# A change to a kernel

A Trainium2 kernel in raw Bass. Each change is traced through the code before it is run; then its result is given, and at the end why.

## The inputs

From the reference program:

~~~python
kernel_name = 'mk_decoder_postln_d2_seqx_r8_d26d7b'
~~~

The reference program's inputs, by name, type and shape:

~~~text
x: float32 [8, 256, 256]
ctx_2048: float32 [8, 64, 256]
L0_attn_in_proj_w: float32 [10272, 256]
L0_attn_conv_w: float32 [6144, 1, 4]
L0_attn_conv_b: float32 [6144]
L0_attn_dt_bias: float32 [32]
L0_attn_A_log: float32 [32]
L0_attn_D: float32 [32]
L0_attn_norm_w: float32 [4096]
L0_attn_out_proj_w: float32 [256, 4096]
L0_xattn_Wq: float32 [256, 256]
L0_xattn_bq: float32 [256]
L0_xattn_Wkv: float32 [256, 512]
L0_xattn_bkv: float32 [512]
L0_xattn_Wp: float32 [256, 256]
L0_xattn_bp: float32 [256]
L0_ffn_gate_w: float32 [704, 256]
L0_ffn_up_w: float32 [704, 256]
L0_ffn_down_w: float32 [256, 704]
L0_ffn_gate_s: float32 [704]
L0_ffn_up_s: float32 [704]
L0_ffn_down_s: float32 [256]
L1_attn_w_norm: float32 [256]
L1_attn_w_qkv: float32 [384, 256]
L1_attn_w_out: float32 [256, 256]
L1_xattn_Wq: float32 [256, 256]
L1_xattn_Wk: float32 [256, 256]
L1_xattn_Wv: float32 [256, 256]
L1_ffn_gate_w: float32 [64, 256]
L1_ffn_w_gate_up: float32 [64, 352, 256]
L1_ffn_w_down: float32 [64, 256, 176]
L1_ffn_ws_gate_up: float32 [704, 256]
L1_ffn_ws_down: float32 [256, 352]
~~~

## The kernel

This version passes the check below. Parts that the changes do not touch are left out, as marked.

~~~python
from contextlib import ExitStack
import numpy as np
import concourse.bass as bass
import concourse.mybir as mybir
F32 = mybir.dt.float32
BF16 = mybir.dt.bfloat16
ALU = mybir.AluOpType
ACT = mybir.ActivationFunctionType
AX = mybir.AxisListType
P = 128
E = 256
KE = E // P
B, S = 8, 256
T = B * S
NT = T // P
TPB = S // P
LN_EPS = 1e-5
LEAD = B + 1
H, HP, N, G, CK = 32, 128, 128, 8, 4
I = H * HP
HG = H // G
# ... lines 22 to 25 left out
GH = G // 2
NP = B // 2
class Resident:
    def __init__(self, nc, ctx):
        def sb(name, shape, dt):
            return ctx.enter_context(nc.sbuf_tensor(name, shape, dt))
        self.x = sb("x_rows", [P, NT, E], F32)
        self.xT = sb("x_cols", [P, KE, T], F32)
        self.ident = sb("ident", [P, P], F32)
        self.identb = sb("identb", [P, P], BF16)
        self.ones = sb("ones", [P, P], F32)
        self.norm_sems = [ctx.enter_context(nc.semaphore(f"norm_{name}"))
                          for name in ("varied", "rooted", "normed", "turned", "kept", "stored")]
        self.mhalf = sb("mhalf", [P, TPB * 32], F32)
        self.blank = sb("blank", [P, ROW], F32)
        self.tiles = nc.dram_tensor("moe_tiles", ((TILES + RING) * P, ROW), F32, kind="Internal").ap()
# ... lines 42 to 47 stand in the diff
        def _(pool):
            for one in sems:
                pool.sem_clear(one)
def forget(pool, r):
    for one in r.spent:
        pool.sem_clear(one)
    r.spent.clear()
def setup_stage(nc, a, r):
    with ExitStack() as ctx, ExitStack() as ctx2:
        loaded = ctx.enter_context(nc.semaphore("setup_loaded"))
# ... lines 58 to 61 left out
        def _(sp):
            sp.dma_start(r.xT[:], a["xT"].rearrange("(k p) t -> p k t", p=P)).then_inc(loaded, 16)
# ... lines 64 to 66 left out
        def _(pool):
            pool.memset(r.ident[:], 0.0)
            pool.memset(r.ones[:], 1.0)
# ... lines 70 to 83 left out
def mamba_stage(nc, a, r):
    with ExitStack() as ctx:
        def sb(name, shape, dt=F32):
            return ctx.enter_context(nc.sbuf_tensor(name, shape, dt))
        def sem(name):
            return ctx.enter_context(nc.semaphore(name))
        cum_rows = nc.dram_tensor("cum_rows", (H, T), F32, kind="Internal").ap()
        cb = sb("cb", [P, NP * GH, 2, TRI])
        dtc = sb("dtc", [P, NT, 2 * H])
        mamba_dt(nc, a, r, cum_rows, dtc)
        for half in range(2):
            mamba_bc(nc, a, r, half, cb)
            mamba_heads(nc, a, r, half, cum_rows, dtc, cb)
def mamba_dt(nc, a, r, cum_rows, dtc):
    with ExitStack() as ctx, ExitStack() as ctx2:
        ctx.callback(lambda: clear(nc, sems))
        def sb(name, shape, dt=F32):
            return ctx.enter_context(nc.sbuf_tensor(name, shape, dt))
        sems = []
        def sem(name):
            sems.append(ctx.enter_context(nc.semaphore(name)))
            return sems[-1]
# ... lines 106 to 111 left out
        ones = sb("dt_ones", [H, S])
        ps = [ctx.enter_context(nc.psum_tensor(f"ps_dt{i}", [P, 512], F32)) for i in range(4)]
        pt = [ctx.enter_context(nc.psum_tensor(f"ps_dtt{i}", [P, 8, 2 * H], F32)) for i in range(2)]
        loaded = sem("dt_loaded")
# ... lines 116 to 121 left out
        turned = sem("dt_turned")
# ... lines 123 to 132 left out
        def _(pe):
# ... lines 134 to 143 left out
            mm.then_inc(turned, 1)
# ... lines 145 to 153 left out
        def _(dve):
# ... lines 155 to 172 left out
            dve.wait_ge(turned, 1)
# ... lines 174 to 184 left out
class Pair:
    def __init__(self, g2, at):
        self.pg, self.q = divmod(at, B // 2)
        self.g2, self.g = g2, g2 * 2 + self.pg
        self.n, self.par = g2 * B + at, at % 2
def pair_turns(eng, slot, ahead):
    def turn(g2, at, last):
        g2, at = (g2, at) if at < B else (g2 + 1, at - B)
        return Pair(g2, at)
    def groups(g2, last):
        for at in range(B):
            slot([turn(g2, at + k, last) if not (last and at + k >= B) else None for k in range(ahead + 1)])
# ... lines 197 to 201 left out
def mamba_bc(nc, a, r, half, cb):
    with ExitStack() as ctx, ExitStack() as ctx2:
        ctx.callback(lambda: clear(nc, sems))
        def sb(name, shape, dt=F32):
            return ctx.enter_context(nc.sbuf_tensor(f"b{half}_{name}", shape, dt))
        sems = []
        def sem(name):
            sems.append(ctx.enter_context(nc.semaphore(f"b{half}_{name}")))
            return sems[-1]
# ... lines 211 to 219 left out
        loaded = [sem(f"bc_loaded{i}") for i in range(2)]
        masked = sem("bc_mask")
        projected = sem("bc_projected")
        tapped = sem("bc_tapped")
        convolved = sem("bc_convolved")
        silued = sem("bc_silued")
# ... lines 226 to 230 left out
        def loads(eng, s):
            if s.q == 0:
                eng.wait_ge(loaded[s.pg], (s.g2 + 1) * 32)
        @block.sync
        def _(sp):
            with sp.Fori(0, GH // 2) as g2:
                for pg in range(2):
                    sp.wait_ge(crossed, LEAD + (g2 * 2 + pg - 1) * (B // 2))
                    sp.dma_start(w[pg][:], a["w_bc"][half * GH + g2 * 2 + pg]).then_inc(loaded[pg], 16)
                    sp.dma_start(par[pg][:], a["bc_par"][half * GH + g2 * 2 + pg]).then_inc(loaded[pg], 16)
        @block.gpsimd
        def _(pool):
# ... lines 243 to 248 left out
            def slot(s):
                pool.wait_ge(kept, LEAD + s[0].n + 1)
                for u in range(2):
                    pool.tensor_tensor(rows(s[0], u), rows(s[0], u), mask[:], ALU.mult)
            pair_turns(pool, slot, 0)
        @block.tensor
        def _(pe):
            for sm in (projected, crossed):
                pe.drain().then_inc(sm, LEAD)
            def project(s):
                loads(pe, s)
                pe.wait_ge(convolved, LEAD + (s.n - 1) * BC)
                for c in range(BC):
# ... lines 262 to 264 left out
                    mm.then_inc(projected, 1)
            def cross(s):
                pe.wait_ge(silued, LEAD + (s.n + 1) * BC)
# ... lines 268 to 273 left out
            def slot(s):
                if s[2]:
                    project(s[2])
                if s[0]:
                    cross(s[0])
            pair_turns(pe, slot, AHEAD)
        @block.scalar
        def _(act):
            for sm in (tapped, silued, kept):
                act.drain().then_inc(sm, LEAD)
            def tap(s):
                loads(act, s)
                act.wait_ge(silued, LEAD + (s.n - 1) * BC)
                for c in range(BC):
                    act.wait_ge(projected, LEAD + s.n * BC + c + 1)
                    act.activation(pre[s.par][c][:], ps[s.par][c][:], ACT.Identity,
                                   bias=par[s.pg][:, c, CK:CK + 1], scale=par[s.pg][:, c, CK - 1:CK]).then_inc(tapped, 1)
            def silu(s):
                act.wait_ge(crossed, LEAD + s.n - 1)
                for c in range(BC):
                    act.wait_ge(convolved, LEAD + s.n * BC + c + 1)
                    act.activation(bc[s.par][c][:], pre[s.par][c][:], ACT.Silu).then_inc(silued, 1)
# ... lines 296 to 300 left out
            def slot(s):
                if s[2]:
                    tap(s[2])
                if s[0]:
                    keep(s[0])
                if s[1]:
                    silu(s[1])
            pair_turns(act, slot, AHEAD)
        @block.vector
        def _(dve):
            dve.drain().then_inc(convolved, LEAD)
            def slot(s):
                s = s[0]
                loads(dve, s)
                for c in range(BC):
                    dve.wait_ge(tapped, LEAD + s.n * BC + c + 1)
# ... lines 317 to 343 stand in the diff
        def sb(name, shape, dt=F32):
            return ctx.enter_context(nc.sbuf_tensor(f"h{half}_{name}", shape, dt))
        def psum(name, shape):
            return ctx.enter_context(nc.psum_tensor(f"h{half}_{name}", shape, F32))
        sems = []
        def sem(name):
            sems.append(ctx.enter_context(nc.semaphore(f"h{half}_{name}")))
            return sems[-1]
        XG = 2
        TW = 2 * TPB
        w_in = [sb(f"w{i}", [P, KE, HG, XG, HP], F32) for i in range(2)]
        w_out = [sb(f"wo{i}", [P, HG, E]) for i in range(2)]
        par = [sb(f"par{i}", [P, HG, NPAR]) for i in range(2)]
        dskip = [sb(f"d{i}", [P, HG]) for i in range(2)]
        cumb = [sb(f"cumb{i}", [P, HG, 2, S]) for i in range(2)]
        sel = [sb(f"sel{i}", [P, TW, 2, HG]) for i in range(2)]
        decay = [sb(f"decay{i}", [P, 2, TRI]) for i in range(HG)]
        pre = [sb(f"pre{i}", [P, 2, S]) for i in range(2)]
        xs = [sb(f"xs{i}", [P, 2 * S]) for i in range(HG)]
        gate = [sb(f"gate{i}", [P, 2 * S]) for i in range(HG)]
        halves = sb("halves", [P, HG])
        tz = [sb(f"tz{i}", [P, 2 * S]) for i in range(2)]
        tx = [sb(f"tx{i}", [P, 2 * S]) for i in range(2)]
# ... lines 367 to 374 stand in the diff
        pz = psum("pz", [P, 2 * S])
        pxt = psum("pxt", [P, TW, HP])
        py = psum("py", [P, 2, S])
        po = [psum(f"po{i}", [P, TPB, E]) for i in range(2)]
        pss = psum("pss", [P, 512])
        loaded = [sem(f"loaded{i}") for i in range(2)]
        cums = [sem(f"cums{i}") for i in range(2)]
        scaled = sem("wout_scaled")
        picked = sem("picked")
        argued = sem("argued")
        decayed = sem("decayed")
        projected = sem("projected")
        gprojected = sem("gprojected")
        tapped = sem("tapped")
        gated = sem("gated")
        opened = sem("opened")
        tanhed = sem("tanhed")
        convolved = sem("convolved")
        silued = sem("silued")
        turned = sem("turned")
        weighed = sem("weighed")
        matched = sem("matched")
# ... lines 397 to 628 stand in the diff
    with ExitStack() as ctx:
        def sb(name, shape, dt=F32):
            return ctx.enter_context(nc.sbuf_tensor(f"{tag}_{name}", shape, dt))
        stats = [sb(f"stats{i}", [P, U, 6]) for i in range(2)]
        mv = [sb(f"mv{i}", [P, U, 2]) for i in range(2)]
        rstd = [sb(f"rstd{i}", [P, U]) for i in range(2)]
        pt = [[ctx.enter_context(nc.psum_tensor(f"{tag}_pt{i}{k}", [P, U * P], F32)) for k in range(KE)] for i in range(2)]
        varied, rooted, normed, turned, kept, stored = r.norm_sems
        block = ctx.enter_context(nc.Block())
        TURNS = NT // U
        at = index * TURNS
        @block.vector
        def _(dve):
# ... lines 642 to 650 left out
            for t in range(TURNS):
                if t + 1 < TURNS:
                    moments(t + 1)
                dve.wait_ge(rooted, at + t + 1)
# ... lines 655 to 659 left out
        def _(pool):
            forget(pool, r)
            for t in range(TURNS):
                pool.wait_ge(varied, at + t + 1)
                pool.tensor_tensor(rstd[t % 2][:], mv[t % 2][:, :, 1], r.mhalf[:, 0:U], ALU.pow).then_inc(rooted, 1)
# ... lines 665 to 673 left out
        def _(pe):
            for t in range(TURNS):
# ... lines 676 to 680 left out
                mm.then_inc(turned, 1)
        @block.scalar
        def _(act):
            for t in range(TURNS):
                act.wait_ge(turned, at + t + 1)
# ... lines 686 to 688 left out
XH, XD = 16, E // 16
M = B * 64
KM = M // P
QS = 64
# ... lines 693 to 704 left out
        def sb(name, shape, dt=F32):
            return ctx.enter_context(nc.sbuf_tensor(name, shape, dt))
# ... lines 707 to 714 left out
def xattn0_context(nc, a, r, keysT, vals, wq, wp, bq, bp):
    with ExitStack() as ctx, ExitStack() as ctx2:
        ctx.callback(lambda: clear(nc, sems))
        def sb(name, shape, dt=F32):
            return ctx.enter_context(nc.sbuf_tensor("xc_" + name, shape, dt))
# ... lines 720 to 722 left out
        def sem(name):
            sems.append(ctx.enter_context(nc.semaphore("xc_" + name)))
            return sems[-1]
# ... lines 726 to 731 left out
        parts = sb("parts", [P, KM * XH, QS], BF16)
        ks = sb("ks", [P, KM * XH])
        kr = sb("kr", [P, KM * XH])
        vb = sb("vb", [P, KE, M])
# ... lines 736 to 741 left out
        loaded = sem("loaded")
        multiplied = sem("multiplied")
        split = sem("split")
        turned = sem("turned")
# ... lines 746 to 760 left out
        def _(pe):
# ... lines 762 to 772 left out
            for m in range(KM):
                for h2 in range(XH // 2):
                    at = m * XH + 2 * h2
                    mm = pe.transpose(pt[m][:, h2 * P:(h2 + 1) * P],
                                      parts[:, at:at + 2, :].rearrange("p a c -> p (a c)"), r.identb[:])
            mm.then_inc(turned, 1)
# ... lines 779 to 783 left out
            mm.then_inc(turned, 1)
        @block.vector
        def _(dve):
            dve.wait_ge(loaded, 9 * 16)
            dve.memset(parts[:], 0.0)
# ... lines 789 to 802 left out
            for part in range(3):
                dve.drain()
                dve.tensor_copy(parts[:, :, part * XD:(part + 1) * XD], resh)
                dve.drain()
                if part < 2:
                    dve.tensor_tensor(resh, resh, parts[:, :, part * XD:(part + 1) * XD], ALU.subtract)
            dve.nop().then_inc(split, 1)
            for f in range(KE):
                dve.tensor_scalar(vb[:, f, :], pv[f][:], bv[:, f:f + 1], None, ALU.add)
            dve.drain()
            dve.tensor_reduce(vs[:], vb[:], AX.X, ALU.max, apply_absolute_value=True)
            dve.drain()
            fake_quant_scales(dve, vs[:], vr[:], vs[:], 1.0 / 127, 1.0)
            for f in range(KE):
                dve.tensor_scalar(vb[:, f, :], vb[:, f, :], vr[:, f:f + 1], ROUND, ALU.mult, ALU.add)
                dve.tensor_scalar(wp[:, f, :], wp[:, f, :], vs[:, f:f + 1], None, ALU.mult)
            dve.drain()
            dve.tensor_scalar(vi[:], vb[:], ROUND, None, ALU.subtract).then_inc(split, 1)
            dve.wait_ge(turned, 1)
            for m in range(KM):
                ins = dve.tensor_copy(keysT[:, :, m * P:(m + 1) * P], pt[m][:].rearrange("p (h k) -> p h k", k=P))
# ... lines 824 to 832 stand in the diff
            return ctx.enter_context(nc.sbuf_tensor("xq_" + name, shape, dt))
        def psum(name, shape, dt=F32):
            return ctx.enter_context(nc.psum_tensor("xq_" + name, shape, dt))
        def sem(name):
            r.spent.append(ctx.enter_context(nc.semaphore("xq_" + name)))
            return r.spent[-1]
# ... lines 839 to 859 left out
        po = psum("po", [P, TPB, E])
# ... lines 861 to 875 left out
        scaled = sem("scaled")
        oturned = sem("oturned")
        okept = sem("okept")
        outed = sem("outed")
        added = sem("added")
# ... lines 881 to 916 left out
        def _(pe):
# ... lines 918 to 965 left out
            def oturn(s):
                pe.wait_ge(scaled, s + 1)
# ... lines 968 to 973 left out
            def out(s):
# ... lines 975 to 979 left out
                mm.then_inc(outed, 1)
# ... lines 981 to 1033 left out
        def _(dve):
# ... lines 1035 to 1064 left out
            def normalise(s):
# ... lines 1066 to 1069 left out
                dve.tensor_tensor(o[:].rearrange("p u (h d) -> p (u h) d", d=XD), po[:].rearrange("p u (h d) -> p (u h) d", d=XD),
                                  inv[:, :, None].to_broadcast([P, TH, XD]), ALU.mult).then_inc(scaled, 1)
            def add(s):
                dve.wait_ge(outed, s + 1)
                dve.wait_ge(based, s + 1)
                rows = r.x[:, s * TPB:(s + 1) * TPB, :]
                dve.tensor_tensor(rows, pt[:], rows, ALU.add).then_inc(added, 1)
# ... lines 1077 to 1090 left out
class Batch:
    def __init__(self, b, par):
        self.b, self.par = b, par
def batch_turns(eng, body):
    last = B - 1
# ... lines 1096 to 1102 left out
def ffn0_stage(nc, a, r):
    C = 512
    with ExitStack() as ctx:
        def sb(name, shape, dt=F32):
            return ctx.enter_context(nc.sbuf_tensor("fa_" + name, shape, dt))
        def psum(name, shape, dt=F32):
            return ctx.enter_context(nc.psum_tensor("f0_" + name, shape, dt))
        def sem(name):
            return ctx.enter_context(nc.semaphore("f0_" + name))
# ... lines 1112 to 1118 left out
        pg = [psum(f"pg{i}", [P, C]) for i in range(2)]
        pu = [psum(f"pu{i}", [P, C]) for i in range(2)]
        po = [psum(f"po{i}", [P, 512]) for i in range(2)]
        loaded = sem("loaded")
        scaled = sem("scaled")
        gated = sem("gated")
        silued = sem("silued")
        hidden = sem("hidden")
        outed = sem("outed")
        added = sem("added")
# ... lines 1129 to 1137 left out
        def _(pe):
            pe.drain().then_inc(outed, LEAD)
            pe.wait_ge(loaded, 80)
            with pe.Fori(0, T // C) as c:
                for f in range(FT):
# ... lines 1143 to 1147 left out
                    mm.then_inc(gated, 1)
                pe.wait_ge(hidden, LEAD + FT * c + FT)
                pe.wait_ge(scaled, 1)
                for t in range(C // P):
                    pe.wait_ge(added, LEAD + ((C // P) * c + t - 1 if t >= 2 else (C // P) * c))
# ... lines 1153 to 1165 left out
        def _(dve):
# ... lines 1167 to 1170 left out
            with dve.Fori(0, T // C) as c:
# ... lines 1172 to 1176 left out
                for t in range(C // P):
                    dve.wait_ge(outed, LEAD + (C // P) * c + t + 1)
                    row = r.x[:, bass.ds(c * (C // P) + t, 1), :].rearrange("p a e -> p (a e)")
                    dve.tensor_tensor(row, po[t % 2][:, 0:E], row, ALU.add).then_inc(added, 1)
AH, AKV = 32, 8
AD = E // AH
# ... lines 1183 to 1189 left out
        def sb(name, shape, dt=F32):
            return ctx.enter_context(nc.sbuf_tensor("a1_" + name, shape, dt))
# ... lines 1192 to 1198 left out
        def sb(name, shape, dt=F32):
            return ctx.enter_context(nc.sbuf_tensor("aw_" + name, shape, dt))
        def sem(name):
            return ctx.enter_context(nc.semaphore("aw_" + name))
# ... lines 1203 to 1206 left out
        loaded = sem("loaded")
# ... lines 1208 to 1248 left out
def attn1_tokens(nc, a, r, wqkv, wout, wscale):
    with ExitStack() as ctx:
        def sb(name, shape, dt=F32):
            return ctx.enter_context(nc.sbuf_tensor("at_" + name, shape, dt))
        def psum(name, shape, dt=F32):
            return ctx.enter_context(nc.psum_tensor("at_" + name, shape, dt))
        def sem(name):
            return ctx.enter_context(nc.semaphore("at_" + name))
        PARTS = 6
# ... lines 1258 to 1269 left out
        sqs = sb("sqs", [P, TPB, E])
# ... lines 1271 to 1298 left out
        po = psum("po", [P, 2, S])
        pu = psum("pu", [P, TPB * 2, 4, 32])
        loaded = sem("loaded")
        cleared = sem("cleared")
        squared = sem("squared")
        varied = sem("varied")
        rooted = sem("rooted")
# ... lines 1306 to 1308 left out
        projected = sem("projected")
# ... lines 1310 to 1329 left out
        outed = sem("outed")
        added = sem("added")
        block = ctx.enter_context(nc.Block())
        BANKS = [("q", 0, 0), ("q", 0, 1), ("q", 1, 0), ("q", 1, 1), ("k", 0, 0), ("k", 1, 0)]
        NB = len(BANKS)
        NQ = TPB * 2
        QORDER, QCOPIES = (0, 2, 4), ((1, 0), (3, 0), (5, 2))
        KORDER, KCOPIES = (0, 1, 3), ((2, 0), (4, 0), (5, 1))
# ... lines 1338 to 1359 left out
        def _(pool):
# ... lines 1361 to 1376 left out
            def root(s):
                pool.wait_ge(varied, s + 1)
                pool.tensor_tensor(rs[:], ss[:], r.mhalf[:, 0:TPB], ALU.pow).then_inc(rooted, 1)
# ... lines 1380 to 1395 left out
        def _(pe):
# ... lines 1397 to 1406 left out
            def project(s):
# ... lines 1408 to 1413 left out
            def pturn(s, n):
                kind, u, half = BANKS[n]
# ... lines 1416 to 1429 left out
            def score(s, d):
                u, head, ni = item(d)
# ... lines 1432 to 1445 left out
            def qturn(s, n):
                u, half = divmod(n, 2)
# ... lines 1448 to 1546 left out
        def _(act):
# ... lines 1548 to 1564 left out
            def pkeep(s, n):
                kind, u, half = BANKS[n]
# ... lines 1567 to 1570 left out
            def qkeep(s, n):
                u, half = divmod(n, 2)
# ... lines 1573 to 1610 left out
        def _(dve):
            dve.wait_ge(loaded, 48)
            dve.wait_ge(cleared, 2)
            def variance(s):
                dve.wait_ge(squared, s + 1)
                after(dve, rooted, s)
                dve.tensor_scalar(ss[:], ss[:], 1.0 / E, BIT_EPS, ALU.mult, ALU.add).then_inc(varied, 1)
# ... lines 1618 to 1649 left out
            def thirds(src, parts):
                for n, part in enumerate(parts):
                    wide = len(part.shape) > len(src.shape)
                    first = part[:, :, :, 0] if wide else part
# ... lines 1654 to 1659 left out
            def splits(s, kind):
                dve.drain()
                if kind == 1:
                    src = rot[:, :, AH:AH + AKV, :]
                    parts, order = [kp[:, :, :, :, AD * n:AD * (n + 1)] for n in range(PARTS)], KORDER
                    after(dve, pturned, s * NB)
                else:
                    src, parts, order = rot[:, :, 0:AH, :], [qp[s % 2][:, :, :, AD * n:AD * (n + 1)] for n in range(PARTS)], QORDER
                    after(dve, qturned, (s - 1) * NQ)
                thirds(src, [parts[at] for at in order]).then_inc(split, 1)
            def top(s, d):
                u, head, ni = item(d)
# ... lines 1672 to 1698 left out
            def add(s):
                dve.drain()
                dve.wait_ge(outed, s + 1)
                for u in range(TPB):
                    row = r.x[:, s * TPB + u, :]
                    ins = dve.scalar_tensor_tensor(out=row, in0=pab[1][:, u * E:(u + 1) * E], scalar=oamax[:, u:u + 1], in1=row,
                                                   op0=ALU.mult, op1=ALU.add)
                ins.then_inc(added, 1)
# ... lines 1707 to 1732 left out
BH, BD = 32, 8
# ... lines 1734 to 1739 left out
        def sb(name, shape, dt=F32):
            return ctx.enter_context(nc.sbuf_tensor("xs_" + name, shape, dt))
# ... lines 1742 to 1746 left out
def xattn1_context(nc, a, r, keysT, vals, wq):
    with ExitStack() as ctx:
        def sb(name, shape, dt=F32):
            return ctx.enter_context(nc.sbuf_tensor("xe_" + name, shape, dt))
        def sem(name):
            return ctx.enter_context(nc.semaphore("xe_" + name))
# ... lines 1753 to 1755 left out
        sq = sb("sq", [P, B, BH, BD])
# ... lines 1757 to 1762 left out
        loaded = sem("loaded")
        cleared = sem("cleared")
        projected = sem("projected")
        emptied = sem("emptied")
        squared = sem("squared")
        rooted = sem("rooted")
        padded = sem("padded")
        turned = sem("turned")
# ... lines 1771 to 1840 left out
def xattn1_queries(nc, a, r, keysT, vals, wq):
    with ExitStack() as ctx:
        def sb(name, shape, dt=F32):
            return ctx.enter_context(nc.sbuf_tensor("xr_" + name, shape, dt))
        def psum(name, shape, dt=F32):
            return ctx.enter_context(nc.psum_tensor("xr_" + name, shape, dt))
        def sem(name):
            return ctx.enter_context(nc.semaphore("xr_" + name))
# ... lines 1849 to 1852 left out
        sq = sb("sq", [P, TPB, E])
# ... lines 1854 to 1866 left out
        po = [psum(f"po{i}", [P, 2, S]) for i in range(2)]
# ... lines 1868 to 1871 left out
        squared = sem("squared")
        rooted = sem("rooted")
# ... lines 1874 to 1883 left out
        NI = PACKS
# ... lines 1885 to 1945 left out
            def slot(cur, nxt, m):
                for ahead, part in ((2, score), (0, mix)):
                    if m + ahead >= 0 and item(cur, nxt, m + ahead):
                        part(*item(cur, nxt, m + ahead))
            def body(prev, cur, nxt):
                for m in range(NI):
                    if nxt and m == QUERY:
                        query(nxt)
                    for n in range(NQ):
                        if nxt and m == TURNS[n]:
                            turn(nxt, n)
                    slot(cur, nxt, m)
                    if m == MTURN:
                        mturn(cur, 0)
                    if prev and m == MTURN2:
                        mturn(prev, 1)
# ... lines 1962 to 1988 left out
            def root(s):
                act.wait_ge(squared, LEAD + s.b + 1)
                act.activation(rs[:], ss[:], ACT.Sqrt).then_inc(rooted, 1)
# ... lines 1992 to 1998 left out
            def body(prev, cur, nxt):
                for m in range(NI):
                    if nxt and m == FETCH:
                        fetch(nxt)
                    for n in range(NQ):
                        if nxt and m == TURNS[n]:
                            keep(nxt, n)
                    if item(cur, nxt, m + 2):
                        exp(*item(cur, nxt, m + 2))
                    if nxt and m == ROOT:
                        root(nxt)
# ... lines 2010 to 2059 left out
            def body(prev, cur, nxt):
                if prev:
                    mkeep(prev, 1)
                if nxt:
                    square(nxt)
                if prev:
                    divide(prev)
                if nxt:
                    norm(nxt)
                mkeep(cur, 0)
# ... lines 2070 to 2076 left out
FE = 176
NE, TOPK = 64, 6
# ... lines 2079 to 2087 left out
def router_stage(nc, a, r, aug, chosen):
    C = 512
    U = C // P
    with ExitStack() as ctx:
        def sb(name, shape, dt=F32):
            return ctx.enter_context(nc.sbuf_tensor("ro_" + name, shape, dt))
        def sem(name):
            r.spent.append(ctx.enter_context(nc.semaphore("ro_" + name)))
            return r.spent[-1]
# ... lines 2097 to 2108 left out
        loaded = sem("loaded")
# ... lines 2110 to 2112 left out
        turned = sem("turned")
# ... lines 2114 to 2185 left out
        def sb(name, shape, dt=F32):
            return ctx.enter_context(nc.sbuf_tensor("moe_" + name, shape, dt))
# ... lines 2188 to 2200 left out
        def sb(name, shape, dt=F32):
            return ctx.enter_context(nc.sbuf_tensor("pl_" + name, shape, dt))
        def sem(name):
            r.spent.append(ctx.enter_context(nc.semaphore("pl_" + name)))
            return r.spent[-1]
        HT = NT // 2
        onesb = sb("onesb", [P, P], BF16)
        before = sb("before", [P, P], BF16)
        count = sb("count", [P, NT + 1, NE])
        tiles = sb("tiles", [P, NE])
        upto = sb("upto", [P, NE])
        first = sb("first", [P, NE])
        ones = sb("ones", [P, NE])
# ... lines 2214 to 2299 left out
def experts_stage(nc, a, r, aug, slots, ends, rounds, expert, held):
    C = 512
    U = C // P
    NB = 3
    with ExitStack() as ctx:
        def sb(name, shape, dt=F32):
            return ctx.enter_context(nc.sbuf_tensor("ex_" + name, shape, dt))
        def psum(name, shape, dt=F32):
            return ctx.enter_context(nc.psum_tensor("ex_" + name, shape, dt))
        def sem(name):
            return ctx.enter_context(nc.semaphore("ex_" + name))
# ... lines 2311 to 2319 left out
        xT = [sb(f"xT{i}", [P, KE, P]) for i in range(2)]
        gate = [sb(f"gate{i}", [P, FE]) for i in range(2)]
# ... lines 2322 to 2325 left out
        pg = [psum(f"pg{i}", [P, C]) for i in range(NB)]
        ph = [psum(f"ph{i}", [P, C]) for i in range(NB)]
        po = [psum(f"po{i}", [P, 512]) for i in range(2)]
# ... lines 2329 to 2338 left out
        loaded = [sem(f"loaded{i}") for i in range(2)]
# ... lines 2340 to 2344 left out
        gated = sem("gated")
        silued = sem("silued")
# ... lines 2347 to 2349 left out
        outed = sem("outed")
        weighed = sem("weighed")
        summed = [sem(f"summed{i}") for i in range(2)]
        released = sem("released")
        finished = sem("finished")
# ... lines 2355 to 2402 left out
            def body(past, g, i):
                pool.wait_ge(weighed, LEAD + g * RING + i + 1)
                if not isinstance(g, int) or i >= 2:
                    pool.wait_ge(summed[i % 2], (g * PER + i // 2) * 16)
                pool.sem_inc(released)
                pool.indirect_dma_start(out=r.sums[i % 2][:, :], out_offset=bass.IndirectOffsetOnAxis(ap=sidx[i][:, 0:1], axis=0),
                                        in_=y[i % 2][:], in_offset=None, compute_op=ALU.add).then_inc(summed[i % 2], 16)
# ... lines 2410 to 2463 left out
            def body(past, g, i):
                j = g * RING + i
                gateup(g, i)
                if not isinstance(g, int) or i >= 1:
                    hturn(j - 1, (i + 1) % 2)
                if not isinstance(g, int) or i >= 2:
                    down(j - 2, i % 2)
                xturn(g + (i + 2) // RING, (i + 2) % RING)
# ... lines 2472 to 2506 left out
            def body(past, g, i):
                j = g * RING + i
                silu(j, i % 2)
                if not isinstance(g, int) or i >= 1:
                    hkeep(j - 1, (i + 1) % 2)
                xkeep(g + (i + 2) // RING, (i + 2) % RING)
                act.wait_ge(noted, j + 1)
                fetch(g + 1, i)
# ... lines 2515 to 2554 left out
            def body(past, g, i):
                j = g * RING + i
                note(past, g, i)
                hide(j, i % 2)
                if not isinstance(g, int) or i >= 2:
                    weigh(j - 2, i % 2, (i + 2) % RING)
# ... lines 2561 to 2586 left out
    gate, wx, wb, wc, wdt = np.split(w, [I, 2 * I, 2 * I + G * N, 2 * I + 2 * G * N])
# ... lines 2588 to 2590 left out
    conv = np.concatenate([i["L0_attn_conv_w"][:, 0, :], i["L0_attn_conv_b"][:, None],
                           padded(i["L0_attn_norm_w"], (I + 2 * G * N,))[:, None]], 1)
# ... lines 2593 to 2635 left out
~~~

## The check

Each version is built for the chip and then run in the instruction-level simulator with its race detector on. The run must end, and the outputs must be finite and agree with the reference within bounds. A version can fail by a data race, a semaphore race, a deadlock, NaN or inf, wrong values, a read of memory that it has not written, or a refusal by the build. The simulator fills memory that was never written with NaN and refuses most reads of bytes that still belong to an earlier tile. The race detector takes semaphore waits and drains, with what follows from them, as order. Queue order serves between TensorE's matmuls and transposes, except in the row-tile case below; on another engine it does not order a compute instruction's write after an earlier compute instruction's read, whatever the distance. It also counts as data races, when nothing orders them, two engines on one PSUM bank and 32-partition quadrant, reads included; two matmuls from different row tiles of one tiling mode into one bank and quadrant; and two Pool instructions in which different Q7 cores both read or both write the same 16 partitions, the cores being counted from each operand's start partition. A wait on an engine's compute instruction covers its earlier compute instructions. Most reads of SBUF or PSUM bytes last written under another tensor's name are refused, padding included.

## Change 1, to the kernel above

~~~diff
--- before.py
+++ after.py
@@ -42,6 +42,9 @@
         self.sums = [nc.dram_tensor(f"moe_sums{i}", (T + P, E), F32, kind="Internal").ap() for i in range(2)]
         self.blanked = ctx.enter_context(nc.semaphore("blanked"))
         self.spent = []
+def after(eng, sem, count):
+    if count > 0:
+        eng.wait_ge(sem, count)
 def clear(nc, sems):
     with nc.Block() as block:
         @block.gpsimd
@@ -317,27 +320,17 @@
                     conv_taps(dve, pre[s.par][c], ps[s.par][c], par[s.pg][:, c, :], 0, None).then_inc(convolved, 1)
             pair_turns(dve, slot, 0)
 class Step:
-    def __init__(self, g2, pg, two, vb):
-        self.g2, self.pg, self.vb, self.two = g2, pg, vb, two
-        self.g = g2 * 2 + pg
-        self.p = two * 2 + vb
-        self.n = self.g * NP + self.p
-        self.opens = isinstance(two, int) and self.p == 0
-def head_turns(eng, body, group=None):
-    def groups(g2, last):
-        for pg in range(2):
-            if group:
-                group(g2, pg)
-            before = Step(g2, 0, NP // 2 - 1, 1) if pg else Step(g2 - 1, 1, NP // 2 - 1, 1)
-            after = Step(g2, 1, 0, 0) if pg == 0 else (None if last else Step(g2 + 1, 0, 0, 0))
-            body(before, Step(g2, pg, 0, 0), Step(g2, pg, 0, 1))
-            with eng.Fori(0, NP // 2 - 1) as i:
-                body(Step(g2, pg, i, 0), Step(g2, pg, i, 1), Step(g2, pg, i + 1, 0))
-                body(Step(g2, pg, i, 1), Step(g2, pg, i + 1, 0), Step(g2, pg, i + 1, 1))
-            body(Step(g2, pg, NP // 2 - 1, 0), Step(g2, pg, NP // 2 - 1, 1), after)
-    with eng.Fori(0, GH // 2 - 1) as g2:
-        groups(g2, False)
-    groups(GH // 2 - 1, True)
+    def __init__(self, n):
+        self.n = n
+        self.g, self.p = divmod(n, NP)
+        self.g2, self.pg = divmod(self.g, 2)
+        self.two, self.vb = divmod(self.p, 2)
+STEPS = [Step(n) for n in range(GH * NP)]
+def head_slots(first, last, body):
+    for k in range(first, len(STEPS) * HG + last):
+        body(k)
+def at_head(h):
+    return (STEPS[h // HG], h % HG, h) if 0 <= h < len(STEPS) * HG else None
 def mamba_heads(nc, a, r, half, cum_rows, dtc, cb):
     with ExitStack() as ctx, ExitStack() as ctx2:
         ctx.callback(lambda: clear(nc, sems))
@@ -367,8 +360,9 @@
         xt = [sb(f"xt{i}", [P, TW, HP]) for i in range(2)]
         mix = [sb(f"mix{i}", [P, 2, TRI]) for i in range(2)]
         y = sb("y", [P, 2 * S])
-        hh = [sb(f"h{i}", [P, 2 * S]) for i in range(2)]
+        hh = [sb(f"h{i}", [P, 2 * S]) for i in range(HG)]
         sq = [sb(f"sq{i}", [P, 2 * S]) for i in range(2)]
+        sqs = [sb(f"sqs{i}", [P, 2 * S]) for i in range(2)]
         var = sb("var", [P, TW])
         rstd = sb("rstd", [P, TW])
         px = [psum(f"px{i}", [P, 2, S]) for i in range(2)]
@@ -397,232 +391,212 @@
         scanned = sem("scanned")
         finished = sem("finished")
         squared = sem("squared")
+        totalled = sem("totalled")
+        pooled = sem("pooled")
         outed = sem("outed")
         vared = sem("vared")
         rooted = sem("rooted")
         added = sem("added")
         block = ctx2.enter_context(nc.Block())
-        def head(cur, nxt, j):
-            step, j = (cur, j) if j < HG else (nxt, j - HG)
-            return (step, j, step.n * HG + j) if step and j >= 0 else None
-        def slot(parts, cur, nxt, j):
+        def slot(parts, k):
             for ahead, part in parts:
-                at = head(cur, nxt, j + ahead)
-                if at:
-                    part(*at)
+                if at_head(k + ahead):
+                    part(*at_head(k + ahead))
         @block.sync
         def _(sp):
-            def group(g2, pg):
-                sp.wait_ge(added, LEAD + (g2 * 2 + pg - 1) * NP)
-                g = (g2 * 2 + pg) * 2 + half
+            def group(s):
+                pg = s.pg
+                after(sp, added, (s.g - 1) * NP)
+                g = s.g * 2 + half
                 sp.dma_start(w_in[pg][:], a["w_xg"][g]).then_inc(loaded[pg], 16)
                 sp.dma_start(w_out[pg][:], a["w_out"][g]).then_inc(loaded[pg], 16)
                 sp.dma_start(par[pg][:], a["h_par"][g]).then_inc(loaded[pg], 16)
                 sp.dma_start(dskip[pg][:], a["d_skip"][g].partition_broadcast(P)).then_inc(loaded[pg], 16)
             def cum(s):
-                sp.wait_ge(argued, LEAD + (s.n - 1) * HG)
+                after(sp, argued, (s.n - 1) * HG)
                 sp.dma_start(cumb[s.vb][:].rearrange("p j u l -> p j (u l)"),
                              cum_rows[bass.ds((s.g * 2 + half) * HG, HG), bass.ds(s.p * 2 * S, 2 * S)].partition_broadcast(P)).then_inc(cums[s.vb], 16)
-            with sp.Fori(0, GH // 2) as g2:
-                for pg in range(2):
-                    group(g2, pg)
-                    with sp.Fori(0, NP // 2) as two:
-                        for vb in range(2):
-                            cum(Step(g2, pg, two, vb))
-            sp.wait_ge(added, LEAD + GH * NP)
+            for s in STEPS:
+                if s.p == 0:
+                    group(s)
+                cum(s)
+            sp.wait_ge(added, len(STEPS))
         @block.gpsimd
         def _(pool):
-            for one in (scaled, matched, argued):
-                pool.drain().then_inc(one, LEAD)
             pool.memset(halves[:], 0.5)
             pool.drain()
-            pool.drain().then_inc(rooted, LEAD - 1)
-            def group(g2, pg):
-                pool.wait_ge(loaded[pg], (g2 + 1) * 64)
+            def group(s):
+                pg = s.pg
+                pool.wait_ge(loaded[pg], (s.g2 + 1) * 64)
                 pool.tensor_tensor(dskip[pg][:], dskip[pg][:], halves[:], ALU.mult)
                 pool.tensor_tensor(w_out[pg][:], w_out[pg][:], par[pg][:, :, CK + 1:CK + 2].to_broadcast([P, HG, E]),
                                    ALU.mult).then_inc(scaled, 1)
             def argue(s, j, h):
                 pool.wait_ge(cums[s.vb], (s.g * (NP // 2) + s.two + 1) * 16)
-                pool.wait_ge(picked, LEAD + s.n + 1)
+                pool.wait_ge(picked, s.n + 1)
                 for u in range(2):
+                    if u == 1 and j == 0 and s.n >= 2:
+                        root(STEPS[s.n - 2])
                     pool.tensor_scalar(decay[j][:, u, 0:S], cumb[s.vb][:, j, u, :], sel[s.vb][:, u * TPB, 1, j:j + 1], 0.0,
                                        ALU.subtract, ALU.min)
                     ins = pool.tensor_scalar(decay[j][:, u, S:TRI], cumb[s.vb][:, j, u, P:S], sel[s.vb][:, u * TPB + 1, 1, j:j + 1], 0.0,
                                              ALU.subtract, ALU.min)
                 ins.then_inc(argued, 1)
             def match(s, j, h):
-                pool.wait_ge(scanned, LEAD + h - 1)
-                pool.wait_ge(decayed, LEAD + h + 1)
+                after(pool, scanned, h - 1)
+                pool.wait_ge(decayed, h + 1)
                 cbj = cb[:, bass.ds(s.p * GH + j, 1), :, :].rearrange("p a u l -> p (a u) l")
                 pool.tensor_tensor(mix[j % 2][:], decay[j][:], cbj, ALU.mult).then_inc(matched, 1)
             def root(s):
-                pool.wait_ge(vared, LEAD + s.n + 1)
-                pool.wait_ge(added, LEAD + s.n)
+                pool.wait_ge(vared, s.n + 1)
+                after(pool, added, s.n)
                 pool.tensor_tensor(rstd[:], var[:], r.mhalf[:, 0:TW], ALU.pow).then_inc(rooted, 1)
             parts = ((2, match), (3, argue))
-            def body(prev, cur, nxt):
-                for j in range(HG):
-                    if j == 0:
-                        root(prev)
-                    slot(parts, cur, nxt, j)
-            for j in range(-3, 0):
-                slot(parts, Step(0, 0, 0, 0), None, j)
-            head_turns(pool, body, group)
-            root(Step(GH // 2 - 1, 1, NP // 2 - 1, 1))
+            def body(k):
+                if k % (HG * NP) == 0 and k < len(STEPS) * HG:
+                    group(STEPS[k // HG])
+                slot(parts, k)
+            head_slots(-3, 0, body)
+            root(STEPS[-2])
+            root(STEPS[-1])
         @block.tensor
         def _(pe):
-            for one in (projected, gprojected, turned, scanned, outed):
-                pe.drain().then_inc(one, LEAD)
             def project(s, j, h):
-                if s.opens and j == 0:
+                if s.p == 0 and j == 0:
                     pe.wait_ge(loaded[s.pg], (s.g2 + 1) * 64)
-                pe.wait_ge(convolved, LEAD + h - 1)
+                after(pe, convolved, h - 1)
                 for k in range(KE):
                     mm = pe.matmul(px[j % 2][:].rearrange("p u l -> p (u l)"), w_in[s.pg][:, k, j, 0, :],
-                                   r.xT[:, k, bass.ds(s.p * 2 * S, 2 * S)], start=(k == 0), stop=(k == KE - 1))
+                                   r.xT[:, k, s.p * 2 * S:(s.p + 1) * 2 * S], start=(k == 0), stop=(k == KE - 1))
                 mm.then_inc(projected, 1)
-                pe.wait_ge(opened, LEAD + h)
+                after(pe, opened, h)
                 for k in range(KE):
-                    mm = pe.matmul(pz[:], w_in[s.pg][:, k, j, 1, :], r.xT[:, k, bass.ds(s.p * 2 * S, 2 * S)],
+                    mm = pe.matmul(pz[:], w_in[s.pg][:, k, j, 1, :], r.xT[:, k, s.p * 2 * S:(s.p + 1) * 2 * S],
                                    start=(k == 0), stop=(k == KE - 1))
                 mm.then_inc(gprojected, 1)
             def scan(s, j, h):
-                pe.wait_ge(weighed, LEAD + h + 1)
-                pe.wait_ge(matched, LEAD + h + 1)
-                pe.wait_ge(finished, LEAD + h)
+                pe.wait_ge(weighed, h + 1)
+                pe.wait_ge(matched, h + 1)
+                after(pe, finished, h)
                 for u in range(2):
                     pe.matmul(py[:, u, :], xt[j % 2][:, u * TPB, :], mix[j % 2][:, u, 0:S], start=True, stop=False)
                     mm = pe.matmul(py[:, u, P:S], xt[j % 2][:, u * TPB + 1, :], mix[j % 2][:, u, S:TRI], start=False, stop=True)
                 mm.then_inc(scanned, 1)
             def turn(s, j, h):
-                pe.wait_ge(silued, LEAD + h + 1)
-                pe.wait_ge(weighed, LEAD + h)
+                pe.wait_ge(silued, h + 1)
+                after(pe, weighed, h)
                 for t in range(TW):
                     mm = pe.transpose(pxt[:, t, :], xs[j][:, t * P:(t + 1) * P], r.ident[:])
                 mm.then_inc(turned, 1)
             def out(s, j, h):
-                pe.wait_ge(finished, LEAD + h + 1)
-                pe.wait_ge(squared, LEAD + h + 1)
+                pe.wait_ge(finished, h + 1)
                 if j == 0:
-                    pe.wait_ge(added, LEAD + s.n)
-                    pe.wait_ge(scaled, LEAD + s.g + 1)
+                    after(pe, added, s.n)
+                    pe.wait_ge(scaled, s.g + 1)
                 for t in range(TW):
-                    pe.matmul(po[t // TPB][:, t % TPB, :], hh[j % 2][:, t * P:(t + 1) * P], w_out[s.pg][:, j, :],
-                              start=(j == 0 and t % TPB == 0), stop=(j == HG - 1), skip_group_check=True)
-                    mm = pe.matmul(pss[:, t:t + 1], sq[j % 2][:, t * P:(t + 1) * P], r.ones[:, 0:1],
-                                   start=(j == 0 and t == 0), stop=(j == HG - 1), skip_group_check=True)
+                    mm = pe.matmul(po[t // TPB][:, t % TPB, :], hh[j][:, t * P:(t + 1) * P], w_out[s.pg][:, j, :],
+                                   start=(j == 0 and t % TPB == 0), stop=(j == HG - 1), skip_group_check=True)
                 mm.then_inc(outed, 1)
-            parts = ((3, project), (1, scan), (2, turn), (0, out))
-            def body(prev, cur, nxt):
-                for j in range(HG):
-                    slot(parts, cur, nxt, j)
-            for j in range(-3, 0):
-                slot(parts, Step(0, 0, 0, 0), None, j)
-            head_turns(pe, body)
+                if j == HG - 1:
+                    pe.wait_ge(totalled, (s.n + 1) * (HG - 1))
+                    after(pe, vared, s.n)
+                    for t in range(TW):
+                        mm = pe.matmul(pss[:, t:t + 1], sqs[s.vb][:, t * P:(t + 1) * P], r.ones[:, 0:1], start=True, stop=True)
+                    mm.then_inc(pooled, 1)
+            parts = ((3, project), (1, scan), (2, turn), (-1, out))
+            head_slots(-3, 1, lambda k: slot(parts, k))
         @block.scalar
         def _(act):
-            for one in (decayed, gated, tapped, tanhed, squared, weighed):
-                act.drain().then_inc(one, LEAD)
             def decays(s, j, h):
-                act.wait_ge(argued, LEAD + h + 1)
+                act.wait_ge(argued, h + 1)
                 act.activation(decay[j][:], decay[j][:], ACT.Exp).then_inc(decayed, 1)
             def square(s, j, h):
-                act.wait_ge(finished, LEAD + h + 1)
-                act.wait_ge(outed, LEAD + h - 1)
-                act.activation(sq[j % 2][:], hh[j % 2][:], ACT.Square).then_inc(squared, 1)
+                act.wait_ge(finished, h + 1)
+                if j == 0:
+                    after(act, pooled, s.n - 1)
+                    act.activation(sqs[s.vb][:], hh[j][:], ACT.Square).then_inc(squared, 1)
+                else:
+                    after(act, totalled, s.n * (HG - 1) + (0, 0, -1, 1)[j])
+                    act.activation(sq[j % 2][:], hh[j][:], ACT.Square).then_inc(squared, 1)
             def activate(s, j, h):
-                if s.opens and j == 0:
+                if s.p == 0 and j == 0:
                     act.wait_ge(loaded[s.pg], (s.g2 + 1) * 64)
-                act.wait_ge(projected, LEAD + h + 1)
-                act.wait_ge(silued, LEAD + h - 1)
+                act.wait_ge(projected, h + 1)
+                after(act, silued, h - 1)
                 act.activation(pre[j % 2][:], px[j % 2][:], ACT.Identity,
                                bias=par[s.pg][:, j, CK:CK + 1], scale=par[s.pg][:, j, CK - 1:CK]).then_inc(tapped, 1)
-                act.wait_ge(gprojected, LEAD + h + 1)
-                act.wait_ge(opened, LEAD + h - 1)
+                act.wait_ge(gprojected, h + 1)
+                after(act, opened, h - 1)
                 act.activation(tz[j % 2][:], pz[:], ACT.Tanh, scale=0.5).then_inc(gated, 1)
             def weigh(s, j, h):
-                act.wait_ge(scanned, LEAD + h - 1)
-                act.wait_ge(turned, LEAD + h + 1)
+                after(act, scanned, h - 1)
+                act.wait_ge(turned, h + 1)
                 for t in range(TW):
                     ins = act.activation(xt[j % 2][:, t, :], pxt[:, t, :], ACT.Copy, scale=sel[s.vb][:, t, 0, j:j + 1])
                 ins.then_inc(weighed, 1)
             def tanh(s, j, h):
-                act.wait_ge(convolved, LEAD + h + 1)
+                act.wait_ge(convolved, h + 1)
                 act.activation(tx[j % 2][:], pre[j % 2][:].rearrange("p u l -> p (u l)"), ACT.Tanh, scale=0.5).then_inc(tanhed, 1)
             parts = ((2, decays), (0, square), (3, activate), (2, weigh), (3, tanh))
-            def body(prev, cur, nxt):
-                for j in range(HG):
-                    slot(parts, cur, nxt, j)
-            for j in range(-3, 0):
-                slot(parts, Step(0, 0, 0, 0), None, j)
-            head_turns(act, body)
+            head_slots(-3, 0, lambda k: slot(parts, k))
         @block.vector
         def _(dve):
-            for one in po:
-                dve.memset(one[:], 0.0)
-            dve.memset(pss[:, 0:TW], 0.0)
-            for one in (picked, convolved, opened, silued, finished):
-                dve.drain().then_inc(one, LEAD)
-            dve.drain().then_inc(vared, LEAD - 1)
-            dve.drain().then_inc(added, LEAD - 1)
             def select(s):
                 for t in range(TW):
                     ins = dve.tensor_copy(sel[s.vb][:, t, :, :],
-                                          dtc[:, bass.ds(s.p * TW + t, 1), :].rearrange("p a (c h) -> p (a c) h", c=2)[:, :, bass.ds((s.g * 2 + half) * HG, HG)])
+                                          dtc[:, s.p * TW + t, :].rearrange("p (c h) -> p c h", c=2)[:, :, (s.g * 2 + half) * HG:(s.g * 2 + half + 1) * HG])
                 ins.then_inc(picked, 1)
             def conv(s, j, h):
-                if s.opens and j == 0:
+                if s.p == 0 and j == 0:
                     dve.wait_ge(loaded[s.pg], (s.g2 + 1) * 64)
-                dve.wait_ge(tapped, LEAD + h + 1)
+                dve.wait_ge(tapped, h + 1)
                 conv_taps(dve, pre[j % 2], px[j % 2], par[s.pg][:, j, :], 0, None).then_inc(convolved, 1)
             def open_(s, j, h):
-                dve.wait_ge(gated, LEAD + h + 1)
+                dve.wait_ge(gated, h + 1)
                 dve.scalar_tensor_tensor(out=gate[j][:], in0=tz[j % 2][:], scalar=1.0, in1=pz[:],
                                          op0=ALU.add, op1=ALU.mult).then_inc(opened, 1)
             def silu(s, j, h):
-                dve.wait_ge(tanhed, LEAD + h + 1)
+                dve.wait_ge(tanhed, h + 1)
                 dve.scalar_tensor_tensor(out=xs[j][:], in0=tx[j % 2][:], scalar=1.0, in1=pre[j % 2][:].rearrange("p u l -> p (u l)"),
                                          op0=ALU.add, op1=ALU.mult).then_inc(silued, 1)
             def finish(s, j, h):
                 if j == 0:
-                    dve.wait_ge(scaled, LEAD + s.g + 1)
-                dve.wait_ge(scanned, LEAD + h + 1)
+                    dve.wait_ge(scaled, s.g + 1)
+                dve.wait_ge(scanned, h + 1)
                 dve.scalar_tensor_tensor(out=y[:], in0=xs[j][:], scalar=dskip[s.pg][:, j:j + 1], in1=py[:].rearrange("p u l -> p (u l)"),
                                          op0=ALU.mult, op1=ALU.add)
                 dve.drain()
-                dve.wait_ge(outed, LEAD + h - 1)
-                dve.tensor_tensor(hh[j % 2][:], y[:], gate[j][:], ALU.mult).then_inc(finished, 1)
+                after(dve, outed, h - HG + 1)
+                dve.tensor_tensor(hh[j][:], y[:], gate[j][:], ALU.mult).then_inc(finished, 1)
+            def total(s, j, h):
+                if j:
+                    dve.wait_ge(squared, h + 1)
+                    dve.tensor_tensor(sqs[s.vb][:], sqs[s.vb][:], sq[j % 2][:], ALU.add).then_inc(totalled, 1)
             def variance(s):
-                dve.wait_ge(outed, LEAD + (s.n + 1) * HG)
-                dve.wait_ge(rooted, LEAD + s.n)
+                dve.wait_ge(pooled, s.n + 1)
+                after(dve, rooted, s.n)
                 dve.tensor_scalar(var[:], pss[:, 0:TW], 1.0 / GS, 4 * MAMBA_EPS, ALU.mult, ALU.add).then_inc(vared, 1)
             def add(s):
-                dve.wait_ge(rooted, LEAD + s.n + 1)
+                dve.wait_ge(rooted, s.n + 1)
                 for t in range(TW):
-                    row = r.x[:, bass.ds(s.p * TW + t, 1), :].rearrange("p a e -> p (a e)")
+                    row = r.x[:, s.p * TW + t, :]
                     ins = dve.scalar_tensor_tensor(out=row, in0=po[t // TPB][:, t % TPB, :], scalar=rstd[:, t:t + 1], in1=row,
                                                    op0=ALU.mult, op1=ALU.add)
                 ins.then_inc(added, 1)
-            def body(prev, cur, nxt):
-                for j in range(HG):
-                    finish(*head(cur, nxt, j))
-                    if j == 0:
-                        variance(prev)
-                    slot(((2, silu),), cur, nxt, j)
-                    if j == 0:
-                        if nxt:
-                            select(nxt)
-                        add(prev)
-                    slot(((3, conv), (3, open_)), cur, nxt, j)
-            first = Step(0, 0, 0, 0)
-            select(first)
-            for j in range(-3, 0):
-                slot(((2, silu), (3, conv), (3, open_)), first, None, j)
-            head_turns(dve, body)
-            last = Step(GH // 2 - 1, 1, NP // 2 - 1, 1)
-            variance(last)
-            add(last)
+            def body(k):
+                n, j = divmod(k, HG)
+                slot(((0, finish), (-1, total), (2, silu)), k)
+                if j == 0 and n + 1 < len(STEPS):
+                    select(STEPS[n + 1])
+                if j == 1 and n >= 1:
+                    variance(STEPS[n - 1])
+                slot(((3, conv), (3, open_)), k)
+                if j == 1 and n >= 1:
+                    add(STEPS[n - 1])
+            select(STEPS[0])
+            head_slots(-3, 1, body)
+            variance(STEPS[-1])
+            add(STEPS[-1])
 def norm_stage(nc, a, r, index, out=None):
     tag = f"norm{index}"
     U = 4
@@ -824,9 +798,6 @@
             ins.then_inc(freed, 1)
             dve.wait_ge(turned, 2)
             dve.tensor_copy(vals[:].rearrange("p m e -> p (m e)"), pt[0][:])
-def after(eng, sem, count):
-    if count > 0:
-        eng.wait_ge(sem, count)
 def xattn0_queries(nc, a, r, keysT, vals, wq, wp, bq, bp):
     with ExitStack() as ctx:
         def sb(name, shape, dt=F32):
~~~

### Trace

1. Hunks in order.
   - `after(eng, sem, count)` moves to the top of the file and is removed lower down; body unchanged.
   - `Step` takes one number; `STEPS` lists GH·NP = 4·4 = 16 steps. `head_slots` and `at_head` replace the `Fori` nest. HG = 4, so there are 64 heads.
   - SBUF: `hh` goes from 2 to 4 tiles and `sqs` adds 2, each [128, 512] fp32 = 2 KiB per partition.
   - Semaphores `totalled` and `pooled` are added. All LEAD offsets and priming drains go.
   - Pool: `root` moves into `argue`. PE: `out` shifts to k-1, and `pss` becomes one sum per step. ACT: `square` writes `sqs` for j = 0, else `sq`. DVE: `total` is new, the PSUM memsets go, and `variance` and `add` move to j = 1.

2. Indices. `Step(7)`: g, p = 1, 3; g2, pg = 0, 1; two, vb = 1, 1. The cum wait `(s.g * (NP // 2) + s.two + 1) * 16` is (2+1+1)·16 = 64, and odd steps 1, 3, 5, 7 give four increments of 16. This agrees.

3. Does `after` exist before its first use? It is defined at module level, and the lower copy is no longer needed by `xattn0_queries`. `Step` no longer uses `after` as a local name. Closed.

4. Group loads. Group 2 waits `added` ≥ 4 before it overwrites `w_in[0]`. Add(3) waits `rooted` ≥ 4, which follows `vared`, which follows `pooled` ≥ 4, which PE issues after out of head 15. The weights' readers are therefore finished. On DVE, add(3) falls at k = 17, while project(32) is at k = 29, so the load can arrive.

5. Can Pool's moved `root` block a cycle? `argue` of step n, j = 0 runs at Pool k = 4n-3 and calls root(n-2), which needs `vared` ≥ n-1. DVE issues variance(n-2) at k = 4n-3.
   - With n = 2: Pool k = 5, variance(0) at DVE k = 5. It needs `pooled` ≥ 1, from out(3) at PE k = 4, which needs `totalled` ≥ 3, from total(3) at DVE k = 4.
   - DVE k = 5 before variance: finish(5) needs scan(5) at PE k = 4, whose matched(5) is from Pool k = 3. total(4) needs square(4), ACT k = 4. silu(7) needs tanh(7), ACT k = 4, whose conv(7) is at DVE k = 4.
   - ACT k = 4 needs decays(6), with argue(6) at Pool k = 3. None needs Pool past its `root`.
   - The last calls: argue covers n-2 up to 13, then `root(STEPS[-2])` is 14 and `root(STEPS[-1])` is 15. Add(14) at DVE k = 61 waits for Pool's root(14) after k = 63; Pool's last real work is match(63) at k = 61, needing scanned ≥ 62 (PE k = 60) and decayed 64 (ACT k = 61). All are reachable, so no cycle.

6. `hh[j]` reuse. finish(h) waits `outed` ≥ h-3, covering out(h-4). `out` no longer waits `squared`; is square(h-4) still covered? DVE has run total(h-2) by then, waiting `squared` ≥ h-1, or if that head is j = 0, total(h-3) waiting ≥ h-2. Either covers h-4.

7. `sq` and `sqs` between ACT and DVE. The table `(0, 0, -1, 1)[j]`: j = 1 waits 3n, so the previous step's j = 3 total has read `sq[1]`; j = 2 waits 3n-1, the previous j = 2 total; j = 3 waits 3n+1, this step's j = 1 total. All exact. j = 0 waits `pooled` ≥ n-1, so step n-2's matmul has read `sqs[vb]`.

8. PSUM. `pss` is rewritten `after(pe, vared, s.n)`, so DVE's read is done. Four single matmuls with start=True clear bits but not data, as the Trainium skill's PSUM page states, so earlier columns survive. For `po`, out at j = 0 waits `added` ≥ n; t%2 = 0 starts, and t%2 = 1 meets clear bits and overwrites. The dropped memsets served the old dummy first variance and add, which are gone.

9. `select(n+1)` at k = 4n follows finish(4n), whose `scanned` ≥ 4n+1 implies that weigh and argue of step n-1 are complete. `sel` is safe. `rstd` and `var` are guarded by `after(pool, added, s.n)` and `after(dve, rooted, s.n)`.

10. DVE against itself on `sqs`. `total` does `dve.tensor_tensor(sqs[s.vb][:], sqs[s.vb][:], sq[j % 2][:], ALU.add)`, three times per step in place, with only `dve.wait_ge(squared, h + 1)` before each. What orders one after the other?
    - Middle trip, step 1: total(5) at k = 6, total(6) at k = 7, total(7) at k = 8. Bodies 7 and 8 each begin with `finish`, which contains `dve.drain()`. total(5) → drain in finish(7) → total(6) → drain in finish(8) → total(7). Ordered.
    - First trip, step 0: the same, with finish(3) and finish(4).
    - Last trip, step 15 (vb = 1): total(61) at k = 62, then finish(63)'s drain at k = 63, then total(62). Body 64 comes from `head_slots(-3, 1, body)`. There `at_head(64)` is None, so `finish` is skipped and no drain is emitted. `at_head(63)` exists, so total(63) follows at once.

11. Does the wait in total(63) give the order instead? It waits `squared` ≥ 64, the increment of square(63). That waited `finished` ≥ 64 and `totalled` ≥ 15·3+1 = 46. The count of 46 is total(61); total(62) is the 47th. finish(63) was issued before total(62). ACT's earlier instructions ask less: square(62) waits `totalled` ≥ 44. So nothing in the chain includes total(62).
    After total(62) in body 63, nothing follows: silu(65), conv(66) and open(66) do not exist, j = 3 fires no variance, and select is excluded. The two are adjacent on DVE, apart from the wait.

12. Result: total(63) reads and writes `sqs[1]`, which total(62) reads and writes, with no drain and no covering semaphore. The check says DVE queue order does not order a write after an earlier read. The Trainium skill's VectorE page also says a same-engine read-after-write is not made safe by the pipeline's own drain, with stale tails seen. The access is whole-tile, so the overlap is complete, and the conflict occurs on every schedule.

13. Other tail accesses on DVE. In variance(15), `pooled` ≥ 16 is behind PE's `totalled` ≥ 48; add(15) waits `rooted` ≥ 16. `y`: finish(h+1) waits `scanned`, whose scan waited `finished` ≥ h+1. Both sound.
    Pool's `decay[j]`: argue(h) follows match(h-1), whose `scanned` ≥ h-2 implies match(h-4). Sound.

14. Space: growth is 8 KiB; visible large tiles (cb 48, x and xT 32, w_in 16, cumb 16, decay 12, the rest about 70 KiB) come to about 196 KiB of 208. `conv_taps` is left out and unchanged.

15. Weighing: no deadlock, refusal or unwritten read appears. The one fault is the undrained pair total(62), total(63) on `sqs[1]` in the final slot, certain on every run and in both halves. The forecast is that the race detector reports it as a data race in the first half's tail.

Verdict before the run: it fails with a data race (chance of passing: 7 in 100).

### Result

The version failed with a data race.

~~~text
RaceCondition: Single-core race (core 0)
READ(h0_sqs1) without proper synchronization with prior op WRITE(h0_sqs1) which is DVE instruction #751, but this READ is only synchronized with DVE instructions through #750.
Prior Instruction I-5804 : DVE TensorTensor wait:S[h0_squared]>=63 out=[dt.float32@h0_sqs1_set:[[512, 128], [1, 512]]] in=[dt.float32@h0_sqs1_set:[[512, 128], [1, 512]], dt.float32@h0_sq0_set:[[512, 128], [1, 512]]] op=AluOpType.add  update:S[h0_totalled]++1
Current Instruction I-5806 : DVE TensorTensor wait:S[h0_squared]>=64 out=[dt.float32@h0_sqs1_set:[[512, 128], [1, 512]]] in=[dt.float32@h0_sqs1_set:[[512, 128], [1, 512]], dt.float32@h0_sq1_set:[[512, 128], [1, 512]]] op=AluOpType.add  update:S[h0_totalled]++1
~~~

## Why change 1 failed

Another version passed the same check. Against the failing version:

~~~diff
--- before.py
+++ after.py
@@ -585,6 +585,8 @@
                 ins.then_inc(added, 1)
             def body(k):
                 n, j = divmod(k, HG)
+                if n == len(STEPS):
+                    dve.drain()
                 slot(((0, finish), (-1, total), (2, silu)), k)
                 if j == 0 and n + 1 < len(STEPS):
                     select(STEPS[n + 1])
~~~

In `total`, each in-place add reads and writes `sqs[s.vb]` behind only `dve.wait_ge(squared, h + 1)`. Elsewhere the `dve.drain()` inside the next slot's `finish` separates two totals.

`head_slots(-3, 1, body)` also runs k = 64. There `at_head(64)` is None, so no `finish` and no drain is emitted. Slot 63 issues `finish(63)`, then `total(62)`; slot 64 goes straight to `total(63)`.

Its wait, `squared` ≥ 64, comes from `square(63)`, which waited `finished` ≥ 64 and `totalled` ≥ 15·3+1 = 46. `total(62)` is increment 47, so no order reaches it. The message shows the pair: I-5804 waits for 63, I-5806 for 64, both on `h0_sqs1`. Its READ is ordered only through #750, while the write is #751.

The deciding rule, from the message and the check's statement of what counts as order, is that, TensorE's matmuls and transposes apart, a read needs a drain or covering wait after the write even on one queue. The repair's `if n == len(STEPS):` and `dve.drain()` act at k = 64, before `total(63)`, and cure the missing order.

The skill's VectorE page says the pipeline flush after each op does not make a same-engine read-after-write safe, but it measured stale data in a tile's tail and in a [P,1] scalar. A full-tile reread in the same order was not measured, so harm on a chip is unclear; not run.

The trace in hindsight. Steps 10 to 12 decided it: the missing drain at k = 64 and the count 46 against 47 both hold on a recount. The message reports the read-after-write half of step 12's conflict.

Step 5 is false in "total(4) needs square(4), ACT k = 4": head 4 has j = 0, and `if j:` makes `total` emit nothing. The finding of no cycle survives.

Step 3 is false in "`Step` no longer uses `after` as a local name": the local stood in `head_turns`.

Step 14 is false in "come to about 196 KiB": its own figures give 48+32+16+16+12+70 = 194. It also rests on left-out sizes and `conv_taps`.

The passing version, which differs by the drain alone, settles the doubts about deadlock, space and `pss` for the simulator.

To carry over. When a software-pipelined loop gets an extra tail slot, check each lagging in-place accumulation there: if the stage that carried the `drain` between two updates is skipped, recount whether any wait covers the previous update.
